# A change to a kernel

A Trainium2 kernel in raw Bass. Each change is traced through the code before it is run; then its result is given, and at the end why.

## The inputs

From the reference program:

~~~python
kernel_name = 'mk_conv_preact_d4_conv_nchw64_r2_196aa5'
~~~

The reference program's inputs, by name, type and shape:

~~~text
x: float32 [4, 32, 64, 64]
L0_conv_W: float32 [1, 1, 9216, 16]
L0_conv_pw: float32 [16, 32, 1, 1]
L0_conv_pb: float32 [16]
L0_conv_cw: float32 [16, 16, 3, 3]
L0_conv_cb: float32 [16]
L1_conv_weights: float32 [32, 32, 9]
L1_conv_tap_offsets: float32 [9, 2]
L2_conv_gk1: float32 [4, 16, 32, 4, 4]
L2_conv_gk2: float32 [4, 1, 16, 1, 1]
L2_conv_w1: float32 [4, 32, 32, 3, 3]
L2_conv_b1: float32 [4, 32]
L2_conv_gamma1: float32 [4, 32]
L2_conv_beta1: float32 [4, 32]
L2_conv_w2: float32 [4, 32, 32, 3, 3]
L2_conv_b2: float32 [4, 32]
L2_conv_gamma2: float32 [4, 32]
L2_conv_beta2: float32 [4, 32]
L3_conv_w1: float32 [10, 32, 32, 3, 3]
L3_conv_w2: float32 [10, 32, 32, 3, 3]
L3_conv_alpha: float32 [10]
L3_conv_bn1_gamma: float32 [32]
L3_conv_bn1_beta: float32 [32]
L3_conv_bn1_mean: float32 [32]
L3_conv_bn1_var: float32 [32]
L3_conv_bn2_gamma: float32 [32]
L3_conv_bn2_beta: float32 [32]
L3_conv_bn2_mean: float32 [32]
L3_conv_bn2_var: float32 [32]
~~~

## The kernel

This version passes the check below. Parts that the changes do not touch are left out, as marked.

~~~python
from contextlib import ExitStack
import concourse.bass as bass
from concourse import mybir
F32 = mybir.dt.float32
F32R = mybir.dt.float32r
I32 = mybir.dt.int32
ALU = mybir.AluOpType
ACT = mybir.ActivationFunctionType
AX = mybir.AxisListType
B, C, H, W = 4, 32, 64, 64
P = B * C
PIX = H * W
E0 = 16
NE = 4
NM = 10
TAPS = 9
PW = W + 2
PH = 68
CH = 512
NCH = PIX // CH
CR = CH // W
EPS = 1e-5
NT = H * PW // P
STRIP_T = 5
SL = STRIP_T * P
S0 = SL + 2 * PW
TIT = 2 * STRIP_T
STEPS = NT // TIT
REST = NT - STEPS * TIT
NDMA = 21
CROWS = 8
REP = H - CROWS + 1
HR = CROWS + 2
CP_ROWS = 7
QR = 16
QROWS = QR + 2
NIMG = PH * PW
NPIX = B * PIX
WIN = 3
FAR = H + 1
FROWS = 2 * FAR + H + 1
FCOLS = 2 * FAR + PW + 1
Z_DIAG = 2
Z_BORDER = Z_DIAG + 1 + 2 * 3 + 1
Z_WEIGHT = Z_BORDER
Z_IMAGE = Z_WEIGHT + 3
Z_LATER = Z_IMAGE + 3
SHARE4_V = [(b, g) for b in range(B) for g in range(4)][:10]
SHARE4_A = [(b, g) for b in range(B) for g in range(4)][10:]
IMG_V = 40
RELU_ROWS = ((8, 16), (16, 24), (24, 32), (32, 40), (6, 8), (40, 48), (48, 56), (56, H - 1))
N_RELU = len(RELU_ROWS)
IDLE_BANKS = (4, 5, 6, 7, 0, 1)
def span(g):
    return max(g - 1, 0), max(1 - g, 0), W - abs(g - 1)
PB, CB, B1, G1, BE1, B2, G2, BE2 = 0, 1, 2, 3, 4, 5, 9, 13
N1G, N1B, N1M, N1V, N2G, N2B, N2M, N2V, AL, DY, DX = 17, 18, 19, 20, 21, 22, 23, 24, 25, 35, 44
NPAR = 53
def build(nc, x, w0, pw, cw, w1, w2a, w2b, w3a, w3b, par, out):
    ctx = ExitStack()
    with ctx:
        cursor = [nc.sbuf_base]
        def sb(name, shape, dt=F32, at=None):
            size = 4
            for n in shape[1:]:
                size *= n
            size = -(-size // 32) * 32
            if at is None:
                at = -(-cursor[0] // 32) * 32
                cursor[0] = at + size
            return nc.alloc_sbuf_tensor_at(name, shape, dt, offset=at), at, at + size
        def sem(name):
            return ctx.enter_context(nc.semaphore(name))
        X = sb("X", [P, PIX])[0]
        U, u_at, _ = sb("U", [P, PIX])
        IMG, img_at, _ = sb("IMG", [P, PH * PW])
        PAR = sb("PAR", [P, NPAR])[0]
        ST = sb("ST", [P, NCH, 6])[0]
        MV = sb("MV", [P, 2])[0]
        VE = sb("VE", [P, 1])[0]
        RS = sb("RS", [P, 1])[0]
        NMR = sb("NMR", [P, 1])[0]
        MHALF = sb("MHALF", [P, C])[0]
        WE = sb("WE", [P, 4, C])[0]
        W1R = sb("W1R", [P, C, TAPS])[0]
        CO = sb("CO", [P, 4, TAPS])[0]
        CX = sb("CX", [P, TAPS])[0]
        XG = sb("XG", [P, 1])[0]
        CT = sb("CT", [P, TAPS])[0]
        OFF = sb("OFF", [P, 4, 2 * TAPS])[0]
        OFI = sb("OFI", [P, 2 * TAPS], I32)[0]
        FARN = sb("FARN", [P, 1], I32)[0]
        FC = sb("FC", [P, 4, TAPS])[0]
        INS = sb("INS", [P, 2])[0]
        WT = sb("WT", [P, C, TAPS])[0]
        SROW = sb("SROW", [P, C])[0]
        AVG = sb("AVG", [P, B, C])[0]
        REPL = sb("REPL", [P, B, C])[0]
        W3E = sb("W3E", [96, 2, 3 * C])[0]
        ONE = sb("ONE", [P, P])[0]
        SDIAG = sb("SDIAG", [P, C])[0]
        ID = sb("ID", [P, P])[0]
        S3 = sb("S3", [P, 8])[0]
        top = cursor[0]
        HI = sb("HI", [P, PH * PW], F32R)[0]
        LO = sb("LO", [P, PH * PW], F32R)[0]
        P1 = sb("P1", [P, PH * PW])[0]
        HS = [sb(f"HS{i}", [P, B, S0], F32R)[0] for i in range(2)]
        LS = [sb(f"LS{i}", [P, B, S0], F32R)[0] for i in range(2)]
        TS = [sb("TS0", [96, B, SL], F32R, at=img_at)[0], sb("TS1", [96, B, SL], F32R, at=u_at)[0]]
        WA = sb("WA", [P, 3, CH], F32R)[0]
        WB = sb("WB", [P, 3, CH], F32R)[0]
        WC = sb("WC", [96, CH], F32R)[0]
        PT, pt_at, _ = sb("PT", [P, 4 * CH + 64])
        RA = sb("RA", [P, 3, CH], at=pt_at)[0]
        PWB = sb("PWB", [P, 2, B, E0])[0]
        CWB = sb("CWB", [P, 6, 2, B, E0])[0]
# ... lines 118 to 120 left out
        PROD = [sb(f"PROD{i}", [P, CH])[0] for i in range(2)]
        RED = [sb(f"RED{i}", [P, P])[0] for i in range(2)]
        assert cursor[0] <= nc.sbuf_usable_end, (cursor[0], nc.sbuf_usable_end)
        hi_end = cursor[0]
        cursor[0] = top
        W2A = sb("W2A", [P, TAPS, NE * C])[0]
        W2B = sb("W2B", [P, TAPS, C])[0]
        W3 = sb("W3", [P, 2, TAPS, C])[0]
        SKF, skf_at, skf_end = sb("SK", [P, B * NIMG])
        SK = SKF[:, :].rearrange("p (b n) -> p b n", b=B)
        HP = sb("HP", [P, B, HR * PW])[0]
        CP = sb("CP", [P, CP_ROWS * PW])[0]
        HQ = sb("HQ", [P, B, QROWS * PW])[0]
        Z = sb("Z", [P, NE, CH])[0]
        Z6 = sb("Z6", [P, NE, W])[0]
        T2 = [sb(f"T2{i}", [P, CH])[0] for i in range(4)]
        ZE = sb("ZE", [P, B])[0]
        EC = sb("EC", [P, NE, H - 7, 2])[0]
        S1 = sb("S1", [P, 5, 6])[0]
        S2 = sb("S2", [P, NE, 3, 6])[0]
        M2 = sb("M2", [P, NE, 2])[0]
        Q2 = sb("Q2", [P, 8, NE])[0]
        OT = [sb(f"OT{i}", [P, CH])[0] for i in range(4)]
        assert cursor[0] <= hi_end
        cursor[0] = skf_at
        RE = [sb(f"RE{i}", [P, B, CH])[0] for i in range(2)]
        cursor[0] = skf_end
        FE = sb("FE", [P, FROWS * PW])[0]
        FS = sb("FS", [P, CR + 1, FCOLS])[0]
        FW = sb("FW", [P, CR + 1, W + 1])[0]
        FB = sb("FB", [P, 4, P])[0]
        assert cursor[0] <= hi_end, (cursor[0], hi_end)
        ps = [ctx.enter_context(nc.psum_tensor(f"ps{i}", [P, CH], F32)) for i in range(8)]
# ... lines 154 to 159 left out
        w3_summed = sem("w3_summed")
        w3_in_sbuf = sem("w3_in_sbuf")
        w3_mixed = sem("w3_mixed")
        pool_step = sem("pool_step")
        vector_step = sem("vector_step")
# ... lines 165 to 198 left out
        bn_input_ready = sem("bn_input_ready")
        bn_power_done = sem("bn_power_done")
        bn2_ready = sem("bn2_ready")
        z_done = sem("z_done")
        conv3_done = sem("conv3_done")
        hidden3_by_vector = sem("hidden3_by_vector")
        hidden3_by_scalar = sem("hidden3_by_scalar")
        halo_by_vector = sem("halo_by_vector")
        halo_by_scalar = sem("halo_by_scalar")
        compact_by_vector = sem("compact_by_vector")
        hidden_by_vector = sem("hidden_by_vector")
        hidden_by_scalar = sem("hidden_by_scalar")
        first_rows_added = sem("first_rows_added")
        z_row6_done = sem("z_row6_done")
        z_by_expert = sem("z_by_expert")
        experts_copied = sem("experts_copied")
        relu_by_vector = sem("relu_by_vector")
        relu_by_scalar = sem("relu_by_scalar")
        experts_summed = sem("experts_summed")
        x3_rows_done = sem("x3_rows_done")
        edge_cols_step = sem("edge_cols_step")
        edge_cols_added = sem("edge_cols_added")
        conv4_done = sem("conv4_done")
        affine4_done = sem("affine4_done")
        out_rows_done = sem("out_rows_done")
        x3_shifted = sem("x3_shifted")
# ... lines 225 to 236 left out
        def rows(ap, r, n, c=1, w=W):
            return ap[:, r * PW:(r + n) * PW].rearrange("p (r c) -> p r c", c=PW)[:, :, c:c + w]
        def para_rows(q, h):
            return PARA[:, 16 * q * PW:16 * (q + 1) * PW].rearrange("p (r h c) -> p r h c", h=2, c=PW)[:, :, h, 0:W]
        def pw_bank(k):
            return ps[(6, 7, 0, 1)[k % 4]]
        def pair_bank(pair):
            return ps[4 + pair % 4][:, 0:2 * P]
        def hidden_rows(b, r, n):
            return HP[:, b, r * PW:(r + n) * PW].rearrange("p (r c) -> p r c", c=PW)[:, :, 1:1 + W]
        def quarter_rows(q, b0, b1, r, n):
            return HQ[32 * q:32 * q + 32, b0:b1, r * PW:(r + n) * PW].rearrange("p b (r c) -> p b r c", c=PW)[:, :, :, 1:1 + W]
        def half_rows(b, h):
            return HQ[:, b, (1 + h * CR) * PW:(1 + (h + 1) * CR) * PW].rearrange("p (r c) -> p r c", c=PW)[:, :, 1:1 + W]
        def relu_px(i):
            r0, r1 = RELU_ROWS[i]
            return r0 * W, (r1 - r0) * W
        def copy_bank(i, b):
            return ps[IDLE_BANKS[(4 * i + b) % len(IDLE_BANKS)]]
        block = ctx.enter_context(nc.Block())
        @block.sync
        def _(sp):
# ... lines 259 to 271 left out
            def stack_hi(s, half, n):
                m = n + 2 * PW
                for b in range(B):
                    for g in range(3):
                        sp.dma_start(HS[half][32 * g:32 * g + 32, b, 0:m].bitcast(F32),
                                     HI[32 * b:32 * b + 32, bass.ds(s * SL + g, m)].bitcast(F32)).then_inc(strip_hi[half], 16)
            def stack_lo(s, half, n):
                m = n + 2 * PW
                for b in range(B):
                    for g, stack in enumerate((HS, LS)):
                        sp.dma_start(stack[half][96:128, b, 0:m].bitcast(F32),
                                     LO[32 * b:32 * b + 32, bass.ds(s * SL + g, m)].bitcast(F32)).then_inc(strip_ready[half], 16)
            def stack_third(s, half, n):
                for b in range(B):
                    for dy in range(3):
                        sp.dma_start(TS[half][32 * dy:32 * dy + 32, b, 0:n].bitcast(F32),
                                     LO[32 * b:32 * b + 32, bass.ds(s * SL + dy * PW + 2, n)].bitcast(F32)).then_inc(strip_ready[half], 16)
            def repeat_hi(half, n, count):
                m = n + 2 * PW
                sp.wait_ge(strip_hi[half], 16 * 12 * count)
                sp.dma_start(LS[half][0:96, :, 0:m].bitcast(F32), HS[half][0:96, :, 0:m].bitcast(F32)).then_inc(strip_ready[half], 16)
# ... lines 293 to 319 left out
            repeat_hi(0, REST * P, STEPS + 1)
            def copy_rows(img, groups, r0, r1, ready):
                n = (r1 - r0 - 1) * PW + W
                for b in range(B):
                    for g in range(groups):
                        a = r0 * PW
                        sp.dma_start(SK[32 * g:32 * g + 32, b, a:a + n], img[32 * b:32 * b + 32, a + g:a + g + n]).then_inc(ready, 16)
            sp.wait_ge(zeroed, Z_IMAGE)
            sp.wait_ge(image_by_vector, 2)
# ... lines 329 to 337 left out
            for n in range(NCH):
                k = 2 * (n % 4) + 1 - n // 4
                sp.wait_ge(out_rows_done, n + 1)
                sp.dma_start(out[:, k * CH:(k + 1) * CH], OT[n % 4][:, :]).then_inc(out_written[n % 4], 16)
            for i in range(4):
                sp.wait_ge(out_written[i], 16 * NCH // 4)
        @block.gpsimd
        def _(gp):
            n = [0]
            def step(ins):
                n[0] += 1
                ins.then_inc(pool_step, 1)
                gp.wait_ge(pool_step, n[0])
# ... lines 351 to 354 left out
            def clear_border(m):
                gp.memset(m[:, 0:PW + 1].bitcast(F32), 0.0).then_inc(zeroed, 1)
                gp.memset(m[:, PW + W + 1:(H + 1) * PW + W + 1].bitcast(F32).rearrange("p (r c) -> p r c", c=PW)[:, :, 0:PW - W], 0.0).then_inc(zeroed, 1)
                gp.memset(m[:, (H + 1) * PW + 1:PH * PW].bitcast(F32), 0.0).then_inc(zeroed, 1)
# ... lines 359 to 365 left out
            def rstd(k):
                gp.wait_ge(var_ready, k)
                gp.tensor_tensor(RS[:, :], VE[:, :], MHALF[:, 0:1], ALU.pow).then_inc(rstd_ready, 1)
                gp.wait_ge(rstd_ready, k)
# ... lines 370 to 416 left out
            for y in range(4):
# ... lines 418 to 422 left out
                step(gp.tensor_tensor(cy, cy, CT[:, :], ALU.add))
                step(gp.tensor_scalar(cy, cy, 0.0, None, ALU.max))
                step(gp.tensor_tensor(cy, cy, CX[:, :], ALU.mult))
            gp.wait_ge(w_l1, 64)
            for y in range(4):
                step(gp.tensor_tensor(WT[:, :, :], W1R[:, :, :], CO[:, y:y + 1, :].broadcast_to([P, C, TAPS]), ALU.mult))
                for k in range(1, TAPS):
                    ins = gp.tensor_tensor(WT[:, :, 0] if k < TAPS - 1 else WE[:, y, :], WT[:, :, 0], WT[:, :, k], ALU.add)
                    step(ins)
            gp.memset(CT[:, :], 0.0).then_inc(w1_mixed, 1)
            gp.wait_ge(w_l3, 32)
            for i, raw in enumerate((WR3, WR3B)):
                eff = W3E[:, i, :]
                step(gp.tensor_scalar(eff, raw[:, 0, :], PAR[0:96, AL:AL + 1], None, ALU.mult))
# ... lines 437 to 440 left out
            step(gp.memset(ONE[:, :], 1.0))
            for i, (g, be, m, v) in enumerate(((N1G, N1B, N1M, N1V), (N2G, N2B, N2M, N2V))):
                sc, sh = S3[:, 2 * i:2 * i + 1], S3[:, 2 * i + 1:2 * i + 2]
                step(gp.tensor_scalar(sc, PAR[:, v:v + 1], 1.0, EPS, ALU.mult, ALU.add))
# ... lines 445 to 451 left out
            def clear_pads(last):
                gp.memset(SK[:, :, 0:PW], 0.0).then_inc(stack_pads_zeroed, 1)
                sk = SK[:, :, PW:19 * PW].rearrange("p b (r c) -> p b r c", c=PW)
                gp.memset(sk[:, :, :, 0:1], 0.0).then_inc(stack_pads_zeroed, 1)
                gp.memset(sk[:, :, :, W - last:W], 0.0).then_inc(stack_pads_zeroed, 1)
            gp.wait_ge(tile_done, 132)
            gp.wait_ge(x1_done, NCH)
            clear_pads(2)
            clear_border(IMG)
            gp.wait_ge(zeroed, Z_IMAGE)
            rstd(2)
            gp.wait_ge(far_known, 1)
            far = gp.value_load(FARN[0:1, 0:1], min_val=0, max_val=1)
            with gp.If(far > 0):
                gp.wait_ge(far_over, 1)
            for m in (CP[:, :], HP[:, :, :], HQ[:, :, :]):
                gp.memset(m, 0.0).then_inc(zeroed, 1)
            rstd(3)
            gp.wait_ge(bn_input_ready, 1)
            gp.tensor_tensor(Q2[:, 7, 1:2], Q2[:, 7, 0:1], MHALF[:, 0:1], ALU.pow).then_inc(bn_power_done, 1)
            gp.wait_ge(bn_input_ready, 4)
            gp.tensor_tensor(Q2[:, 4, :], Q2[:, 3, :], MHALF[:, 0:NE], ALU.pow).then_inc(bn_power_done, 1)
            gp.wait_ge(w3_in_sbuf, 4)
            gp.tensor_tensor(W3[:, 0, :, :], W3[:, 0, :, :], SROW[:, :].rearrange("p (a o) -> p a o", a=1).broadcast_to([P, TAPS, C]),
                             ALU.mult).then_inc(w3_mixed, 1)
            gp.wait_ge(norm2_done, 1)
            gp.wait_ge(z_row6_done, NE)
            edge = lambda m: m[:, 6 * W:(H - 1) * W].rearrange("p (r c) -> p r c", c=W)[:, :, 0:W:W - 1]
            gp.tensor_tensor(EC[:, :, :, :], edge(U).rearrange("p (a r) c -> p a r c", a=1).broadcast_to([P, NE, H - 7, 2]),
                             Z6[:, :, 0:W:W - 1].rearrange("p e (a c) -> p e a c", a=1).broadcast_to([P, NE, H - 7, 2]), ALU.add).then_inc(edge_cols_step, 1)
            gp.wait_ge(edge_cols_step, 1)
            gp.tensor_scalar(EC[:, :, :, :], EC[:, :, :, :], 0.0, None, ALU.max).then_inc(edge_cols_step, 1)
            gp.wait_ge(edge_cols_step, 2)
            gp.tensor_tensor(EC[:, 0:2, :, :], EC[:, 0:2, :, :], EC[:, 2:4, :, :], ALU.add).then_inc(edge_cols_step, 1)
            gp.wait_ge(edge_cols_step, 3)
            gp.tensor_tensor(EC[:, 0, :, :], EC[:, 0, :, :], EC[:, 1, :, :], ALU.add).then_inc(edge_cols_step, 1)
            gp.wait_ge(edge_cols_step, 4)
            gp.tensor_tensor(edge(X), edge(X), EC[:, 0, :, :], ALU.add).then_inc(edge_cols_added, 1)
            for e in range(NE):
                gp.wait_ge(z_done, e + 1)
                gp.tensor_tensor(T2[e][:, 0:6 * W], U[:, 0:6 * W], Z[:, e, 0:6 * W], ALU.add)
                gp.tensor_tensor(T2[e][:, 6 * W:7 * W], U[:, (H - 1) * W:PIX], Z[:, e, 7 * W:8 * W], ALU.add).then_inc(first_rows_added, 1)
            rstd(4)
        @block.scalar
        def _(act):
            act.wait_ge(zeroed, Z_BORDER)
            def hi(k):
                act.wait_ge(norm0_done, k + 1)
                act.activation(rows(HI, 1 + k * CR, CR), U[:, k * CH:(k + 1) * CH].rearrange("p (r c) -> p r c", c=W), ACT.Copy).then_inc(hi_done, 1)
            hi(0)
            hi(1)
            act.wait_ge(w_par, 16)
            for k in range(NCH):
                act.wait_ge(pw_conv_done, k + 1)
                act.activation(rows(P1[0:64, :], 1 + k * CR, CR), pw_bank(k)[0:64, :].rearrange("p (r c) -> p r c", c=W), ACT.Relu,
                               bias=PAR[0:64, PB:PB + 1]).then_inc(p1_lower_done, 1)
                if k + 2 < NCH:
# ... lines 509 to 517 left out
            for pair in range(2):
# ... lines 519 to 521 left out
                act.activation(P1[:, g * P:(g + n) * P], pair_bank(pair)[:, 0:n * P], ACT.Copy).then_inc(block0_in_sbuf, 1)
            def norm(out_ap, k0, k1, p=slice(0, P), c0=0, c1=W):
                return act.activation(out_ap, X[p, k0 * W:k1 * W].rearrange("p (r c) -> p r c", c=W)[:, :, c0:c1], ACT.Identity,
                                      bias=NMR[p, 0:1], scale=RS[p, 0:1])
            def image_and_stack(base, first_rows, share, own):
# ... lines 527 to 529 left out
                act.wait_ge(stack_pads_zeroed, 3)
                for n, (r0, r1) in enumerate(((0, first_rows), (first_rows, first_rows + CR))):
                    for b, g in share:
                        pixel0, col0, width = span(g)
                        ins = norm(SK[32 * g:32 * g + 32, b, (1 + r0) * PW:(1 + r1) * PW].rearrange("p (r c) -> p r c", c=PW)[:, :, col0:col0 + width],
                                   r0, r1, slice(32 * b, 32 * b + 32), pixel0, pixel0 + width)
                    ins.then_inc(own, 1)
                    if n == 0:
                        norm(rows(IMG, 1 + 7 * CR, CR), 7 * CR, 8 * CR).then_inc(image_by_scalar, 1)
            image_and_stack(1, CR + 2, SHARE4_A, stack1_by_scalar)
            act.wait_ge(coef_ready, 2)
            act.wait_ge(zeroed, Z_LATER)
            act.activation(U[:, :], X[:, :], ACT.Identity, bias=NMR[:, 0:1], scale=RS[:, 0:1]).then_inc(norm2_done, 1)
            act.wait_ge(w3_summed, 1)
            for x in range(3):
                act.activation(W3[:, :, 3 * x:3 * x + 3, :], ps[4 + x][:, 0:6 * C].rearrange("p (i t o) -> p i t o", i=2, o=C), ACT.Copy).then_inc(w3_in_sbuf, 1)
            act.activation(SROW[:, :], ps[4][:, 6 * C:7 * C], ACT.Copy).then_inc(w3_in_sbuf, 1)
            act.wait_ge(bn1_ready, 1)
            for b in (1, 3):
                act.activation(hidden_rows(b, 1, 5), ps[b][:, 0:5 * W].rearrange("p (r c) -> p r c", c=W), ACT.Relu, bias=Q2[:, 7, 3:4],
                               scale=Q2[:, 7, 2:3]).then_inc(hidden_by_scalar, 1)
            act.wait_ge(bn2_ready, 1)
            for e in range(NE):
                act.wait_ge(z_row6_done, e + 1)
                act.activation(Z[:, e, :], ps[e][:, :], ACT.Identity, bias=Q2[:, 6, e:e + 1], scale=Q2[:, 5, e:e + 1]).then_inc(z_done, 1)
            act.wait_ge(z_by_expert, 1)
            for i in range(N_RELU):
                _, m = relu_px(i)
                if i >= 2:
                    act.wait_ge(experts_summed, i - 1)
                for b in range(1, B):
                    act.wait_ge(experts_copied, B * i + b + 1)
                    act.activation(RE[i % 2][:, b, 0:m], copy_bank(i, b)[:, 0:m], ACT.Relu, bias=ZE[:, b:b + 1]).then_inc(relu_by_scalar, 1)
            act.wait_ge(coef_ready, 3)
            norm(rows(IMG, 1 + IMG_V, H - IMG_V), IMG_V, H).then_inc(image_by_scalar, 1)
            act.wait_ge(w3_mixed, 1)
            act.wait_ge(image_by_vector, 4)
            act.wait_ge(image_by_scalar, 4)
            act.activation(X[:, :], X[:, :], ACT.Identity, bias=S3[:, 3:4]).then_inc(x3_shifted, 1)
            for h in range(2):
                act.wait_ge(conv3_done, h + 1)
                for b in range(2):
                    act.activation(half_rows(b, h), ps[4 * h + b][:, :].rearrange("p (r c) -> p r c", c=W), ACT.Relu,
                                   bias=S3[:, 1:2]).then_inc(hidden3_by_scalar, 1)
                act.wait_ge(hidden3_by_scalar, 2 * h + 2)
                for q in range(3):
                    if h == 0:
                        act.activation(quarter_rows(q, 0, 2, QR + 1, 1), quarter_rows(q + 1, 0, 2, 1, 1), ACT.Copy).then_inc(halo_by_scalar, 1)
                    else:
                        act.activation(quarter_rows(q + 1, 0, 2, 0, 1), quarter_rows(q, 0, 2, QR, 1), ACT.Copy).then_inc(halo_by_scalar, 1)
        @block.tensor
        def _(pe):
            pe.wait_ge(w_pw, 64)
            for k in range(NCH):
                pe.wait_ge(norm0_done, k + 1)
                if k >= 4:
                    pe.wait_ge(p1_lower_done, k - 3)
                    pe.wait_ge(p1_upper_done, k - 3)
                pe.matmul(pw_bank(k)[:, :], PWB[:, :, :, :], U[:, k * CH:(k + 1) * CH], start=True, stop=True).then_inc(pw_conv_done, 1)
            pe.wait_ge(w_cw, 16 * 6 * B)
            for q in range(4):
# ... lines 591 to 602 left out
            for q in range(5):
                pe.wait_ge(para_even_done, min(q + 1, 4))
                pe.wait_ge(para_odd_done, min(q + 1, 4))
                if q >= 2:
                    pe.wait_ge(pt_in_sbuf, q - 1)
                for t in range(8 if q < 4 else 1):
                    a = (8 * q + t) * P
                    ins = pe.transpose(ps[6 + q % 2][:, t * 64:(t + 1) * 64], PARA[:, a:a + P], ID[0:64, 0:64])
                ins.then_inc(pt_done, 1)
            def tile(half, t, b):
                px = lambda s, off, k=P: s[half][0:k, b, off + t * P:off + (t + 1) * P]
                for dy in range(3):
                    pe.matmul(ps[b][:, :], px(HS, dy * PW), WA[:, dy, :], start=(dy == 0), stop=False)
                    pe.matmul(ps[b][:, :], px(LS, dy * PW), WB[:, dy, :], start=False, stop=False)
                pe.matmul(ps[b][:, :], px(TS, 0, 96), WC[:, :], start=False, stop=True).then_inc(tile_done, 1)
            def back(j, g, it=0):
                pe.wait_ge(sum_done, 4 * g + 4)
                first = isinstance(it, int) and it == 0
                if j == 8:
                    pe.wait_ge(block0_in_sbuf, STRIP_T * it + 1)
                elif j == 0 and not first:
                    pe.wait_ge(block0_in_sbuf, STRIP_T * it)
                elif j % 2 == 0 and not first:
                    pe.wait_ge(block0_in_sbuf, STRIP_T * (it - 1) + j // 2 + 1)
                pe.transpose(pair_bank(j // 2)[:, j % 2 * P:(j % 2 + 1) * P], RED[j % 2][:, :], ID[:, :]).then_inc(sums_transposed, 1)
# ... lines 628 to 647 left out
            def conv(k, wt, slots, done):
                for y in range(slots):
                    for b in range(B):
                        ins = pe.matmul(ps[k % 4][32 * b:32 * b + 32, :], wt(y), rows(SK[:, b, :], k * CR + y, CR, 0),
                                        start=(y == 0), stop=(y == slots - 1))
                ins.then_inc(done, 1)
            def engine_rows(k, ev, ea):
                if k < 2:
                    pe.wait_ge(ev, k + 1)
                    pe.wait_ge(ea, k + 1)
# ... lines 658 to 682 left out
            for t in range(TAPS):
                for b in range(B):
                    p = slice(32 * b, 32 * b + 32)
                    ins = pe.matmul(ps[b][:, 0:5 * W], W2A[p, t, :], rows(CP[p, :], t % 3, 5, t // 3), start=(t == 0), stop=(t == TAPS - 1))
            ins.then_inc(masked_conv1_done, 1)
            pe.wait_ge(hidden_by_vector, 3)
            pe.wait_ge(hidden_by_scalar, 2)
            for t in range(TAPS):
                for e in range(NE):
                    p = slice(32 * e, 32 * e + 32)
                    for b in range(B):
                        ins = pe.matmul(ps[e][32 * b:32 * b + 32, :], W2B[p, t, :], rows(HP[p, b, :], t % 3, CROWS, t // 3),
                                        start=(t == 0), stop=(t == TAPS - 1))
            ins.then_inc(masked_conv2_done, 1)
            for i, q in ((0, 0), (1, 2)):
                pe.wait_ge(bn_input_ready, 2 + i)
                pe.matmul(ps[4][:, 8 * i:8 * i + NE], AVG[:, :, :], Q2[:, q, :], start=True, stop=True).then_inc(averaged, 1)
            pe.wait_ge(bn_input_ready, 4)
            pe.wait_ge(norm2_done, 1)
            def copy_experts(i):
                a, m = relu_px(i)
                for b in range(B):
                    use = 4 * i + b - len(IDLE_BANKS)
                    if use >= 0 and use % B == 0:
                        pe.wait_ge(relu_by_vector, use // B + 1)
                    elif use >= 0:
                        pe.wait_ge(relu_by_scalar, use // B * (B - 1) + use % B)
                    p = slice(32 * b, 32 * b + 32)
                    pe.matmul(copy_bank(i, b)[:, 0:m], REPL[p, :, :], U[p, a:a + m], start=True, stop=True).then_inc(experts_copied, 1)
            copy_experts(0)
            pe.wait_ge(z_row6_done, NE)
            pe.wait_ge(z_done, NE)
            for i in range(N_RELU):
                if i + 1 < N_RELU:
                    copy_experts(i + 1)
                _, m = relu_px(i)
                pe.wait_ge(relu_by_vector, i + 1)
                pe.wait_ge(relu_by_scalar, (B - 1) * (i + 1))
                if i >= 2:
                    pe.wait_ge(x3_rows_done, i - 1)
                for b in range(B):
                    ins = pe.matmul(ps[2 + i % 2][32 * b:32 * b + 32, 0:m], REPL[:, 0, :], RE[i % 2][:, b, 0:m], start=True, stop=True)
                ins.then_inc(experts_summed, 1)
            pe.wait_ge(x3_rows_done, N_RELU)
            pe.wait_ge(w3_mixed, 1)
            pe.wait_ge(image_by_vector, 4)
            pe.wait_ge(image_by_scalar, 4)
            for h in range(2):
                for t in range(TAPS):
                    for b in range(B):
                        p = slice(32 * b, 32 * b + 32)
                        for q in range(4):
                            ins = pe.matmul(ps[4 * h + b][32 * q:32 * q + 32, :], W3[p, 0, t, :], rows(IMG[p, :], QR * q + CR * h + t % 3, CR, t // 3),
                                            start=(t == 0), stop=(t == TAPS - 1))
                ins.then_inc(conv3_done, 1)
            pe.wait_ge(hidden3_by_vector, 4)
            pe.wait_ge(hidden3_by_scalar, 4)
            for n in range(2):
# ... lines 741 to 743 left out
                for t in range(TAPS):
                    for q in range(4):
                        p = slice(32 * q, 32 * q + 32)
                        for b in range(B):
                            ins = pe.matmul(ps[4 * n + q][32 * b:32 * b + 32, :], W3[p, 1, t, :], rows(HQ[p, b, :], CR * h + t % 3, CR, t // 3),
                                            start=(t == 0), stop=(t == TAPS - 1))
                ins.then_inc(conv4_done, 1)
        @block.vector
        def _(ve):
            n = [0]
            def step(ins):
                n[0] += 1
                ins.then_inc(vector_step, 1)
                ve.wait_ge(vector_step, n[0])
            def coefs(k):
                step(ve.bn_aggr(MV[:, :], ST[:, :, :]))
                ve.tensor_scalar(VE[:, :], MV[:, 1:2], EPS, None, ALU.add).then_inc(var_ready, 1)
                ve.wait_ge(rstd_ready, k)
                ins = ve.scalar_tensor_tensor(NMR[:, :], MV[:, 0:1], -1.0, RS[:, :], ALU.mult, ALU.mult)
                if k > 1:
                    ins.then_inc(coef_ready, 1)
# ... lines 765 to 770 left out
            for k in range(NCH):
                ve.tensor_scalar(U[:, k * CH:(k + 1) * CH], X[:, k * CH:(k + 1) * CH], MV[:, 0:1], RS[:, 0:1], ALU.subtract, ALU.mult).then_inc(norm0_done, 1)
            ve.wait_ge(w_par, 16)
            for k in range(NCH):
                ve.wait_ge(pw_conv_done, k + 1)
                ve.tensor_scalar(rows(P1[64:128, :], k * CR, CR), pw_bank(k)[64:128, :].rearrange("p (r c) -> p r c", c=W),
                                 PAR[64:128, PB:PB + 1], 0.0, ALU.add, ALU.max).then_inc(p1_upper_done, 1)
            ve.wait_ge(w_main, 64)
            ve.tensor_copy(WA[:, :, :], RA[:, :, :]).then_inc(w0_split, 1)
# ... lines 780 to 790 left out
            for q in range(5):
                ve.wait_ge(pt_done, q + 1)
                n_pt = CH if q < 4 else 64
                ve.tensor_copy(PT[:, q * CH:q * CH + n_pt], ps[6 + q % 2][:, 0:n_pt]).then_inc(pt_in_sbuf, 1)
            ve.wait_ge(pt_in_sbuf, 5)
            def reduce(j, b, m):
                ve.wait_ge(product_done, m + 1)
                ve.tensor_reduce(RED[j % 2][:, 32 * b:32 * b + 32], PROD[b % 2][:, :].rearrange("p (o e) -> p o e", e=E0), AX.X, ALU.add).then_inc(sum_done, 1)
            def finish_chunk(k):
                ve.wait_ge(block0_in_sbuf, 2 * k + 3)
                xs = X[:, bass.ds(k * CH, CH)].rearrange("p (r c) -> p r c", c=W)
                d = P1[:, bass.ds(k * (CR * PW), CR * PW)].rearrange("p (r c) -> p r c", c=PW)[:, :, 0:W]
                ve.tensor_tensor(xs, d, xs, ALU.add).then_inc(x1_done, 1)
                ve.wait_ge(x1_done, k + 1)
                ve.bn_stats(ST[:, bass.ds(k, 1), :], xs).then_inc(stats1_done, 1)
            def product(b, g):
                m = 4 * g + b
                ve.wait_ge(tile_done, m + 1)
                if not isinstance(m, int) or m >= 2:
                    ve.wait_ge(sum_done, m - 1)
                para = PT[:, bass.ds(g * (B * E0) + b * E0, E0)]
                ve.tensor_tensor(PROD[b % 2][:, :].rearrange("p (o e) -> p o e", e=E0), ps[b][:, :].rearrange("p (o e) -> p o e", e=E0),
                                 para.rearrange("p (a e) -> p a e", a=1).broadcast_to([P, C, E0]), ALU.mult).then_inc(product_done, 1)
            def block0(it, tiles, finish, first=False):
                for j in range(tiles):
# ... lines 816 to 832 left out
            ve.wait_ge(stats1_done, NCH)
            def norm(out_ap, k0, k1, p=slice(0, P), c0=0, c1=W):
                return ve.tensor_scalar(out_ap, X[p, k0 * W:k1 * W].rearrange("p (r c) -> p r c", c=W)[:, :, c0:c1],
                                        MV[p, 0:1], RS[p, 0:1], ALU.subtract, ALU.mult)
            def image_and_stack(first_rows, share, own):
                for k in (2, 4):
                    norm(rows(IMG, 1 + k * CR, CR), k * CR, (k + 1) * CR).then_inc(image_by_vector, 1)
                ve.wait_ge(stack_pads_zeroed, 3)
                for n, (r0, r1) in enumerate(((0, first_rows), (first_rows, first_rows + CR))):
                    for b, g in share:
                        pixel0, col0, width = span(g)
                        ins = norm(SK[32 * g:32 * g + 32, b, (1 + r0) * PW:(1 + r1) * PW].rearrange("p (r c) -> p r c", c=PW)[:, :, col0:col0 + width],
                                   r0, r1, slice(32 * b, 32 * b + 32), pixel0, pixel0 + width)
                    ins.then_inc(own, 1)
                    if n == 0:
                        norm(rows(IMG, 1 + 6 * CR, CR), 6 * CR, 7 * CR).then_inc(image_by_vector, 1)
# ... lines 849 to 897 left out
            for b in range(B):
                ins = ve.bn_stats(S1[:, b, :], ps[b][:, 0:5 * W])
            step(ins)
            step(ve.bn_aggr(M2[:, 0, :], S1[:, :, :]))
            ve.tensor_scalar(Q2[:, 7, 0:1], M2[:, 0, 1:2], EPS, None, ALU.add).then_inc(bn_input_ready, 1)
            step(ve.tensor_tensor(M2[:, 1, 0:1], M2[:, 0, 0:1], PAR[:, B1:B1 + 1], ALU.add))
            step(ve.tensor_tensor(M2[:, 1, 1:2], PAR[:, B1:B1 + 1], M2[:, 1, 0:1], ALU.subtract))
            ve.wait_ge(bn_power_done, 1)
            step(ve.tensor_tensor(Q2[:, 7, 2:3], Q2[:, 7, 1:2], PAR[:, G1:G1 + 1], ALU.mult))
            ve.scalar_tensor_tensor(Q2[:, 7, 3:4], M2[:, 1, 1:2], Q2[:, 7, 2:3], PAR[:, BE1:BE1 + 1], ALU.mult, ALU.add).then_inc(bn1_ready, 1)
            ve.wait_ge(bn1_ready, 1)
            for b in (0, 2):
                step(ve.tensor_scalar(hidden_rows(b, 1, 5), ps[b][:, 0:5 * W].rearrange("p (r c) -> p r c", c=W), Q2[:, 7, 2:3], Q2[:, 7, 3:4],
                                      ALU.mult, ALU.add))
                ve.tensor_scalar(hidden_rows(b, 1, 5), hidden_rows(b, 1, 5), 0.0, None, ALU.max).then_inc(hidden_by_vector, 1)
            ve.tensor_scalar(HP[:, :, 6 * PW:9 * PW].rearrange("p b (r c) -> p b r c", c=PW)[:, :, :, 1:1 + W],
                             Q2[:, 7, 3:4].rearrange("p (a b c) -> p a b c", a=1, b=1).broadcast_to([P, B, 3, W]), 0.0, None, ALU.max).then_inc(hidden_by_vector, 1)
            ve.wait_ge(masked_conv2_done, 1)
            for e in range(NE):
                ve.bn_stats(S2[:, e, 0, :], ps[e][:, 0:6 * W])
                ve.bn_stats(S2[:, e, 1, :], ps[e][:, 6 * W:7 * W])
                ins = ve.bn_stats(S2[:, e, 2, :], ps[e][:, 7 * W:8 * W])
            step(ins)
            for i in (0, 2, 3, 5):
# ... lines 922 to 925 left out
            step(ins)
            ve.tensor_copy(Q2[:, 0, :], M2[:, :, 0]).then_inc(bn_input_ready, 1)
            ve.wait_ge(averaged, 1)
            step(ve.tensor_copy(Q2[:, 1, :], ps[4][:, 0:NE]))
            step(ve.tensor_tensor(Q2[:, 2, :], Q2[:, 0, :], Q2[:, 1, :], ALU.subtract))
            step(ve.tensor_tensor(Q2[:, 2, :], Q2[:, 2, :], Q2[:, 2, :], ALU.mult))
            ve.tensor_tensor(Q2[:, 2, :], Q2[:, 2, :], M2[:, :, 1], ALU.add).then_inc(bn_input_ready, 1)
            ve.wait_ge(averaged, 2)
            ve.tensor_scalar(Q2[:, 3, :], ps[4][:, 8:8 + NE], EPS, None, ALU.add).then_inc(bn_input_ready, 1)
            step(ve.tensor_tensor(Q2[:, 1, :], Q2[:, 1, :], PAR[:, B2:B2 + NE], ALU.add))
            step(ve.tensor_tensor(Q2[:, 1, :], PAR[:, B2:B2 + NE], Q2[:, 1, :], ALU.subtract))
            ve.wait_ge(bn_power_done, 2)
            step(ve.tensor_tensor(Q2[:, 5, :], Q2[:, 4, :], PAR[:, G2:G2 + NE], ALU.mult))
            step(ve.tensor_tensor(Q2[:, 6, :], Q2[:, 1, :], Q2[:, 5, :], ALU.mult))
            ve.tensor_tensor(Q2[:, 6, :], Q2[:, 6, :], PAR[:, BE2:BE2 + NE], ALU.add).then_inc(bn2_ready, 1)
            ve.wait_ge(bn2_ready, 1)
            for e in range(NE):
                ins = ve.tensor_scalar(Z6[:, e, :], ps[e][:, 6 * W:7 * W], Q2[:, 5, e:e + 1], Q2[:, 6, e:e + 1], ALU.mult, ALU.add).then_inc(z_row6_done, 1)
            ve.wait_ge(z_row6_done, NE)
            for b in range(B):
                for e in range(NE):
                    ins = ve.tensor_copy(ZE[32 * e:32 * e + 32, b:b + 1], Z6[32 * b:32 * b + 32, e, 1:2])
            ins.then_inc(z_by_expert, 1)
            ve.wait_ge(z_by_expert, 1)
            def relu_share(i):
                _, m = relu_px(i)
                ve.wait_ge(experts_copied, B * i + 1)
                if i >= 2:
                    ve.wait_ge(experts_summed, i - 1)
                ve.tensor_scalar(RE[i % 2][:, 0, 0:m], copy_bank(i, 0)[:, 0:m], ZE[:, 0:1], 0.0, ALU.add, ALU.max).then_inc(relu_by_vector, 1)
            def rows_of_edge(e):
                ve.wait_ge(first_rows_added, e + 1)
                for a, m, t0 in ((0, 6 * W, 0), ((H - 1) * W, W, 6 * W)):
                    ins = ve.scalar_tensor_tensor(X[:, a:a + m], T2[e][:, t0:t0 + m], 0.0, X[:, a:a + m], ALU.max, ALU.add)
                step(ins)
            relu_share(0)
            for i in range(N_RELU):
                r0, r1 = RELU_ROWS[i]
                if i + 1 < N_RELU:
                    relu_share(i + 1)
                inner = lambda m, n: m.rearrange("p (r c) -> p r c", c=W)[:, 0:n, 1:W - 1]
                ve.wait_ge(experts_summed, i + 1)
                xs = inner(X[:, r0 * W:r1 * W], r1 - r0)
                ve.tensor_tensor(xs, inner(ps[2 + i % 2][:, 0:(r1 - r0) * W], r1 - r0), xs, ALU.add).then_inc(x3_rows_done, 1)
                if i == 2:
                    ve.wait_ge(edge_cols_added, 1)
                if i in (3, 5):
                    for e in range(i - 3, i - 1):
                        rows_of_edge(e)
                if i == 2:
                    ready = (1, 2)
                elif i == 6:
                    ready = (0, 5, 6)
                else:
                    ready = {3: (3,), 4: (4,), 7: (7,)}.get(i, ())
                if ready:
                    ve.wait_ge(x3_rows_done, i + 1)
                for k in ready:
                    ins = ve.bn_stats(ST[:, k, :], X[:, k * CH:(k + 1) * CH])
            step(ins)
            coefs(4)
            norm(rows(IMG, 1, IMG_V), 0, IMG_V).then_inc(image_by_vector, 1)
            ve.wait_ge(w3_mixed, 1)
            for h in range(2):
                ve.wait_ge(conv3_done, h + 1)
                for b in range(2, 4):
                    ve.tensor_scalar(half_rows(b, h), ps[4 * h + b][:, :].rearrange("p (r c) -> p r c", c=W), S3[:, 1:2], 0.0,
                                     ALU.add, ALU.max).then_inc(hidden3_by_vector, 1)
                ve.wait_ge(hidden3_by_vector, 2 * h + 2)
                for q in range(3):
                    if h == 0:
                        ve.tensor_copy(quarter_rows(q, 2, 4, QR + 1, 1), quarter_rows(q + 1, 2, 4, 1, 1)).then_inc(halo_by_vector, 1)
                    else:
                        ve.tensor_copy(quarter_rows(q + 1, 2, 4, 0, 1), quarter_rows(q, 2, 4, QR, 1)).then_inc(halo_by_vector, 1)
            ve.wait_ge(image_by_vector, 4)
            ve.wait_ge(image_by_scalar, 4)
            ve.wait_ge(x3_shifted, 1)
            for n in range(NCH):
                k = 2 * (n % 4) + 1 - n // 4
                ve.wait_ge(conv4_done, n // 4 + 1)
                ve.scalar_tensor_tensor(T2[n % 4][:, :].rearrange("p (r c) -> p r c", c=W), ps[n][:, :].rearrange("p (r c) -> p r c", c=W),
                                        S3[:, 2:3], rows(IMG, 1 + k * CR, CR), ALU.mult, ALU.add).then_inc(affine4_done, 1)
                ve.wait_ge(affine4_done, n + 1)
                if n >= 4:
                    ve.wait_ge(out_written[n % 4], 16 * (n // 4))
                ve.scalar_tensor_tensor(OT[n % 4][:, :], T2[n % 4][:, :], S3[:, 4:5], X[:, k * CH:(k + 1) * CH], ALU.max, ALU.add).then_inc(out_rows_done, 1)
def kernel(**inputs):
    import numpy as np
# ... lines 1014 to 1016 left out
    col = lambda a: np.tile(a, P // a.size).reshape(P, 1)
    row = lambda a: np.broadcast_to(a.reshape(1, -1), (P, a.size))
    eo = lambda a: np.tile(a.T, (B, 1))
    par = np.concatenate(
# ... lines 1021 to 1025 left out
    arrays = {
        'x': g['x'].reshape(P, PIX),
        'w0': g['L0_conv_W'].reshape(C, C, TAPS, E0).transpose(2, 1, 0, 3).reshape(TAPS, C, C * E0),
        'pw': np.broadcast_to(g['L0_conv_pw'].reshape(E0, C).T[:, None, :], (C, 2, E0)),
        'cw': g['L0_conv_cw'].transpose(1, 2, 3, 0),
        'w1': g['L1_conv_weights'].transpose(1, 0, 2),
# ... lines 1032 to 1038 left out
    ins, args = {}, []
    for name, a in arrays.items():
        ins['in_' + name] = np.ascontiguousarray(a)
        args.append(nc.dram_tensor('in_' + name, a.shape, F32, kind="ExternalInput").ap())
    args.append(nc.dram_tensor("out_x", (P, PIX), F32, kind="ExternalOutput").ap())
# ... lines 1044 to 1047 left out
~~~

## The check

Each version is built for the chip and then run in the instruction-level simulator with its race detector on. The run must end, and the outputs must be finite and agree with the reference within bounds. A version can fail by a data race, a semaphore race, a deadlock, NaN or inf, wrong values, a read of memory that it has not written, or a refusal by the build. The simulator fills memory that was never written with NaN and refuses most reads of bytes that still belong to an earlier tile.

## Change 1, to the kernel above

~~~diff
--- before.py
+++ after.py
@@ -48,8 +48,9 @@
 SHARE4_V = [(b, g) for b in range(B) for g in range(4)][:10]
 SHARE4_A = [(b, g) for b in range(B) for g in range(4)][10:]
 IMG_V = 40
-RELU_ROWS = ((8, 16), (16, 24), (24, 32), (32, 40), (6, 8), (40, 48), (48, 56), (56, H - 1))
+RELU_ROWS = ((8, 16), (16, 24), (24, 32), (32, 40), (40, 48), (48, 56), (56, H - 1), (6, 8))
 N_RELU = len(RELU_ROWS)
+Z_ORDER = (2, 3, 0, 1)
 IDLE_BANKS = (4, 5, 6, 7, 0, 1)
 def span(g):
     return max(g - 1, 0), max(1 - g, 0), W - abs(g - 1)
@@ -132,7 +133,6 @@
         CP = sb("CP", [P, CP_ROWS * PW])[0]
         HQ = sb("HQ", [P, B, QROWS * PW])[0]
         Z = sb("Z", [P, NE, CH])[0]
-        Z6 = sb("Z6", [P, NE, W])[0]
         T2 = [sb(f"T2{i}", [P, CH])[0] for i in range(4)]
         ZE = sb("ZE", [P, B])[0]
         EC = sb("EC", [P, NE, H - 7, 2])[0]
@@ -208,8 +208,10 @@
         compact_by_vector = sem("compact_by_vector")
         hidden_by_vector = sem("hidden_by_vector")
         hidden_by_scalar = sem("hidden_by_scalar")
-        first_rows_added = sem("first_rows_added")
-        z_row6_done = sem("z_row6_done")
+        edge_rows_step = sem("edge_rows_step")
+        edge_rows_relu = sem("edge_rows_relu")
+        edge_sum_step = sem("edge_sum_step")
+        edge_rows_added = sem("edge_rows_added")
         z_by_expert = sem("z_by_expert")
         experts_copied = sem("experts_copied")
         relu_by_vector = sem("relu_by_vector")
@@ -467,18 +469,24 @@
             for m in (CP[:, :], HP[:, :, :], HQ[:, :, :]):
                 gp.memset(m, 0.0).then_inc(zeroed, 1)
             rstd(3)
+            gp.wait_ge(w3_in_sbuf, 4)
+            gp.tensor_tensor(W3[:, 0, :, :], W3[:, 0, :, :], SROW[:, :].rearrange("p (a o) -> p a o", a=1).broadcast_to([P, TAPS, C]),
+                             ALU.mult).then_inc(w3_mixed, 1)
             gp.wait_ge(bn_input_ready, 1)
             gp.tensor_tensor(Q2[:, 7, 1:2], Q2[:, 7, 0:1], MHALF[:, 0:1], ALU.pow).then_inc(bn_power_done, 1)
             gp.wait_ge(bn_input_ready, 4)
             gp.tensor_tensor(Q2[:, 4, :], Q2[:, 3, :], MHALF[:, 0:NE], ALU.pow).then_inc(bn_power_done, 1)
-            gp.wait_ge(w3_in_sbuf, 4)
-            gp.tensor_tensor(W3[:, 0, :, :], W3[:, 0, :, :], SROW[:, :].rearrange("p (a o) -> p a o", a=1).broadcast_to([P, TAPS, C]),
-                             ALU.mult).then_inc(w3_mixed, 1)
             gp.wait_ge(norm2_done, 1)
-            gp.wait_ge(z_row6_done, NE)
             edge = lambda m: m[:, 6 * W:(H - 1) * W].rearrange("p (r c) -> p r c", c=W)[:, :, 0:W:W - 1]
+            def edge_rows(n):
+                e = Z_ORDER[n]
+                gp.wait_ge(z_done, n + 1)
+                gp.tensor_tensor(T2[e][:, 0:6 * W], U[:, 0:6 * W], Z[:, e, 0:6 * W], ALU.add)
+                gp.tensor_tensor(T2[e][:, 6 * W:7 * W], U[:, (H - 1) * W:PIX], Z[:, e, 7 * W:8 * W], ALU.add).then_inc(edge_rows_step, 1)
+            edge_rows(0)
+            gp.wait_ge(z_done, NE)
             gp.tensor_tensor(EC[:, :, :, :], edge(U).rearrange("p (a r) c -> p a r c", a=1).broadcast_to([P, NE, H - 7, 2]),
-                             Z6[:, :, 0:W:W - 1].rearrange("p e (a c) -> p e a c", a=1).broadcast_to([P, NE, H - 7, 2]), ALU.add).then_inc(edge_cols_step, 1)
+                             Z[:, :, 6 * W:7 * W:W - 1].rearrange("p e (a c) -> p e a c", a=1).broadcast_to([P, NE, H - 7, 2]), ALU.add).then_inc(edge_cols_step, 1)
             gp.wait_ge(edge_cols_step, 1)
             gp.tensor_scalar(EC[:, :, :, :], EC[:, :, :, :], 0.0, None, ALU.max).then_inc(edge_cols_step, 1)
             gp.wait_ge(edge_cols_step, 2)
@@ -487,10 +495,17 @@
             gp.tensor_tensor(EC[:, 0, :, :], EC[:, 0, :, :], EC[:, 1, :, :], ALU.add).then_inc(edge_cols_step, 1)
             gp.wait_ge(edge_cols_step, 4)
             gp.tensor_tensor(edge(X), edge(X), EC[:, 0, :, :], ALU.add).then_inc(edge_cols_added, 1)
-            for e in range(NE):
-                gp.wait_ge(z_done, e + 1)
-                gp.tensor_tensor(T2[e][:, 0:6 * W], U[:, 0:6 * W], Z[:, e, 0:6 * W], ALU.add)
-                gp.tensor_tensor(T2[e][:, 6 * W:7 * W], U[:, (H - 1) * W:PIX], Z[:, e, 7 * W:8 * W], ALU.add).then_inc(first_rows_added, 1)
+            for e in range(1, NE):
+                edge_rows(e)
+            gp.wait_ge(edge_rows_relu, 2)
+            gp.tensor_tensor(T2[2][:, 0:7 * W], T2[2][:, 0:7 * W], T2[3][:, 0:7 * W], ALU.add).then_inc(edge_sum_step, 1)
+            gp.wait_ge(edge_rows_relu, 4)
+            gp.tensor_tensor(T2[0][:, 0:7 * W], T2[0][:, 0:7 * W], T2[1][:, 0:7 * W], ALU.add).then_inc(edge_sum_step, 1)
+            gp.wait_ge(edge_sum_step, 2)
+            gp.tensor_tensor(T2[0][:, 0:7 * W], T2[0][:, 0:7 * W], T2[2][:, 0:7 * W], ALU.add).then_inc(edge_sum_step, 1)
+            gp.wait_ge(edge_sum_step, 3)
+            gp.tensor_tensor(X[:, 0:6 * W], X[:, 0:6 * W], T2[0][:, 0:6 * W], ALU.add).then_inc(edge_rows_added, 1)
+            gp.tensor_tensor(X[:, (H - 1) * W:PIX], X[:, (H - 1) * W:PIX], T2[0][:, 6 * W:7 * W], ALU.add).then_inc(edge_rows_added, 1)
             rstd(4)
         @block.scalar
         def _(act):
@@ -549,17 +564,22 @@
                 act.activation(hidden_rows(b, 1, 5), ps[b][:, 0:5 * W].rearrange("p (r c) -> p r c", c=W), ACT.Relu, bias=Q2[:, 7, 3:4],
                                scale=Q2[:, 7, 2:3]).then_inc(hidden_by_scalar, 1)
             act.wait_ge(bn2_ready, 1)
-            for e in range(NE):
-                act.wait_ge(z_row6_done, e + 1)
+            for n, e in enumerate(Z_ORDER):
+                if n >= 2:
+                    act.wait_ge(z_by_expert, n - 1)
                 act.activation(Z[:, e, :], ps[e][:, :], ACT.Identity, bias=Q2[:, 6, e:e + 1], scale=Q2[:, 5, e:e + 1]).then_inc(z_done, 1)
-            act.wait_ge(z_by_expert, 1)
             for i in range(N_RELU):
                 _, m = relu_px(i)
+                if i == 0:
+                    act.wait_ge(z_by_expert, NE)
                 if i >= 2:
                     act.wait_ge(experts_summed, i - 1)
                 for b in range(1, B):
                     act.wait_ge(experts_copied, B * i + b + 1)
                     act.activation(RE[i % 2][:, b, 0:m], copy_bank(i, b)[:, 0:m], ACT.Relu, bias=ZE[:, b:b + 1]).then_inc(relu_by_scalar, 1)
+                if 1 <= i <= NE:
+                    act.wait_ge(edge_rows_step, i)
+                    act.activation(T2[Z_ORDER[i - 1]][:, 0:7 * W], T2[Z_ORDER[i - 1]][:, 0:7 * W], ACT.Relu).then_inc(edge_rows_relu, 1)
             act.wait_ge(coef_ready, 3)
             norm(rows(IMG, 1 + IMG_V, H - IMG_V), IMG_V, H).then_inc(image_by_scalar, 1)
             act.wait_ge(w3_mixed, 1)
@@ -710,7 +730,7 @@
                     p = slice(32 * b, 32 * b + 32)
                     pe.matmul(copy_bank(i, b)[:, 0:m], REPL[p, :, :], U[p, a:a + m], start=True, stop=True).then_inc(experts_copied, 1)
             copy_experts(0)
-            pe.wait_ge(z_row6_done, NE)
+            pe.wait_ge(z_by_expert, NE)
             pe.wait_ge(z_done, NE)
             for i in range(N_RELU):
                 if i + 1 < N_RELU:
@@ -940,48 +960,42 @@
             ve.tensor_tensor(Q2[:, 6, :], Q2[:, 6, :], PAR[:, BE2:BE2 + NE], ALU.add).then_inc(bn2_ready, 1)
             ve.wait_ge(bn2_ready, 1)
             for e in range(NE):
-                ins = ve.tensor_scalar(Z6[:, e, :], ps[e][:, 6 * W:7 * W], Q2[:, 5, e:e + 1], Q2[:, 6, e:e + 1], ALU.mult, ALU.add).then_inc(z_row6_done, 1)
-            ve.wait_ge(z_row6_done, NE)
-            for b in range(B):
-                for e in range(NE):
-                    ins = ve.tensor_copy(ZE[32 * e:32 * e + 32, b:b + 1], Z6[32 * b:32 * b + 32, e, 1:2])
-            ins.then_inc(z_by_expert, 1)
-            ve.wait_ge(z_by_expert, 1)
+                if e >= 2:
+                    ve.wait_ge(z_done, e - 1)
+                for b in range(B):
+                    p = slice(32 * b, 32 * b + 32)
+                    ins = ve.tensor_scalar(ZE[32 * e:32 * e + 32, b:b + 1], ps[e][p, 6 * W + 1:6 * W + 2], Q2[p, 5, e:e + 1], Q2[p, 6, e:e + 1],
+                                           ALU.mult, ALU.add)
+                ins.then_inc(z_by_expert, 1)
+            ve.wait_ge(z_by_expert, NE)
             def relu_share(i):
                 _, m = relu_px(i)
                 ve.wait_ge(experts_copied, B * i + 1)
                 if i >= 2:
                     ve.wait_ge(experts_summed, i - 1)
                 ve.tensor_scalar(RE[i % 2][:, 0, 0:m], copy_bank(i, 0)[:, 0:m], ZE[:, 0:1], 0.0, ALU.add, ALU.max).then_inc(relu_by_vector, 1)
-            def rows_of_edge(e):
-                ve.wait_ge(first_rows_added, e + 1)
-                for a, m, t0 in ((0, 6 * W, 0), ((H - 1) * W, W, 6 * W)):
-                    ins = ve.scalar_tensor_tensor(X[:, a:a + m], T2[e][:, t0:t0 + m], 0.0, X[:, a:a + m], ALU.max, ALU.add)
-                step(ins)
+            def stats3(k):
+                return ve.bn_stats(ST[:, k, :], X[:, k * CH:(k + 1) * CH])
             relu_share(0)
             for i in range(N_RELU):
                 r0, r1 = RELU_ROWS[i]
                 if i + 1 < N_RELU:
                     relu_share(i + 1)
+                if i == 3:
+                    ve.wait_ge(edge_cols_added, 1)
+                if i >= 3:
+                    ve.wait_ge(x3_rows_done, i - 1)
+                    stats3(i - 2)
                 inner = lambda m, n: m.rearrange("p (r c) -> p r c", c=W)[:, 0:n, 1:W - 1]
                 ve.wait_ge(experts_summed, i + 1)
                 xs = inner(X[:, r0 * W:r1 * W], r1 - r0)
                 ve.tensor_tensor(xs, inner(ps[2 + i % 2][:, 0:(r1 - r0) * W], r1 - r0), xs, ALU.add).then_inc(x3_rows_done, 1)
-                if i == 2:
-                    ve.wait_ge(edge_cols_added, 1)
-                if i in (3, 5):
-                    for e in range(i - 3, i - 1):
-                        rows_of_edge(e)
-                if i == 2:
-                    ready = (1, 2)
-                elif i == 6:
-                    ready = (0, 5, 6)
-                else:
-                    ready = {3: (3,), 4: (4,), 7: (7,)}.get(i, ())
-                if ready:
-                    ve.wait_ge(x3_rows_done, i + 1)
-                for k in ready:
-                    ins = ve.bn_stats(ST[:, k, :], X[:, k * CH:(k + 1) * CH])
+            ve.wait_ge(x3_rows_done, N_RELU - 1)
+            stats3(N_RELU - 2)
+            ve.wait_ge(edge_rows_added, 2)
+            stats3(N_RELU - 1)
+            ve.wait_ge(x3_rows_done, N_RELU)
+            ins = stats3(0)
             step(ins)
             coefs(4)
             norm(rows(IMG, 1, IMG_V), 0, IMG_V).then_inc(image_by_vector, 1)
~~~

### Trace

1. Hunks in order.
- Constants: `RELU_ROWS` moves (6, 8) to the end; `Z_ORDER = (2, 3, 0, 1)` is new.
- SBUF: `Z6` (1024 bytes per partition) goes, so `T2`, `ZE`, `EC` and later tiles shift down.
- Semaphores: `first_rows_added` and `z_row6_done` go; `edge_rows_step`, `edge_rows_relu`, `edge_sum_step`, `edge_rows_added` come.
- gpsimd: the W3 multiply moves ahead of both power ops; edge rows go in `Z_ORDER`; EC reads `Z`; a T2 sum tree and two adds into X are new.
- scalar: Z is made in `Z_ORDER` with `z_by_expert` waits; in-place Relu on T2 is added in the relu loop.
- tensor: one wait becomes `z_by_expert` at NE.
- vector: ZE is computed straight from `ps[e]`; `rows_of_edge` goes; bn_stats calls are rescheduled as `stats3`.

2. Does the earlier W3 multiply deadlock? Pool now needs `w3_in_sbuf` 4 before `bn_power_done` 1. ScalarE supplies it after `act.wait_ge(w3_summed, 1)`, ahead of its `bn1_ready` wait. The sum lands in ps[4..6], so TensorE makes it. The producing line is left out, but no line is left out between `masked_conv1_done` and the `hidden_by_scalar` wait, and ScalarE cannot supply that hidden before `w3_summed`. So TensorE issues the sum before `masked_conv1_done`. Nothing there can depend on `bn_power_done`, which itself needs `bn_input_ready` 1, hence masked conv 1. Pool's `rstd(3)` stays earlier. No cycle. The reader in conv3 still has `pe.wait_ge(w3_mixed, 1)`.

3. Banks 0 to 3 are shared by VectorE (ZE) and ScalarE (Z). The Trainium skill states that two engines on one bank and quadrant collide, reads included.
- VectorE e=0, 1 reads ps[0], ps[1] unguarded; ScalarE n=0, 1 reads ps[2], ps[3]. Disjoint.
- ScalarE n=2 (ps[0]) waits `z_by_expert` 1; n=3 (ps[1]) waits 2.
- VectorE e=2 (ps[2]) waits `z_done` 1, and the first Z is e=2; e=3 waits 2, and the second is e=3.
Each side's first two trips need nothing from the other, so no cycle and no collision. Earlier VectorE bn_stats reads lie before `bn2_ready`.

4. Is the new ZE instruction legal and equal in value? Input is `ps[e][p, 6 * W + 1:6 * W + 2]`, one PSUM tensor; both pointer scalars are Q2 on the same partitions p, same dtype; output starts at 32e. There are not two SBUF tensor inputs, so the hang condition in the Trainium skill for VectorE is not met. Column 385 is row 6, column 1, the old `Z6[..., 1:2]`; scale Q2[5] and shift Q2[6] match. The increment is on the last of four b; VectorE's queue is strict FIFO, and the readers wait for `z_by_expert` NE on VectorE, ScalarE (i == 0) and through data on TensorE. Q2 is ordered by `ve.wait_ge(bn2_ready, 1)`.

5. TensorE: `copy_experts(0)` uses banks 4 to 7. `copy_experts(1)` uses 0, 1, 4, 5 and comes after `z_by_expert` NE and `z_done` NE, so all reads of banks 0 to 3 have ended. Sums go to ps[2 + i % 2] after the same waits. The reuse waits inside the loops count by i, not by row range. Lengths are now 512 for i=0..5, 448 for i=6, 128 for i=7, and every reader slices by the same `relu_px` or `RELU_ROWS` entry.

6. EC reads `Z[:, :, 6 * W:7 * W:W - 1]`: columns 384 and 447, two elements, like Z6's 0 and 63. `gp.wait_ge(z_done, NE)` precedes it, so Z is written.

7. T2 chain. Pool `edge_rows(n)` waits `z_done` n+1, which is when `Z_ORDER[n]` is ready, and writes 0:384 and 384:448. The step increment sits on the second write; each Q7 core runs its shares in order, and that increment needs all cores done. ScalarE at i=1..4 waits `edge_rows_step` i and relus `T2[Z_ORDER[i - 1]]`: T2[2], T2[3], T2[0], T2[1]. Pool then waits `edge_rows_relu` 2 and sums 2+3, waits 4 and sums 0+1, waits `edge_sum_step` 2 for the final sum, and 3 before X. Every cross-instruction Pool read has a semaphore. All indices agree.

8. Can ScalarE stall Pool and Pool stall ScalarE? Pool issues all four edge_rows before it waits for a relu; between them only EC steps, which depend on Pool and `z_done`. ScalarE's i=4 waits therefore complete. VectorE at i=3 waits `edge_cols_added`, which needs no relu progress. No deadlock.

9. X writers. Pool now adds rows 0..5 and row 63; VectorE adds columns 1..62 of rows 6..62; Pool's edge covers columns 0 and 63 of rows 6..62. These are disjoint. Older readers of X on VectorE and ScalarE precede `bn2_ready` and `z_done`, which Pool has awaited.

10. Stats. At i=3, `edge_cols_added` is awaited, `x3_rows_done` 2 is awaited, and chunk 1 is rows 8..15, entry 0. At i=5, count 4 covers chunk 3, entry 2. At i=7, count 6 covers chunk 5, entry 4. After the loop, count 7 covers chunk 6 (entry 5) and the inner part of chunk 7 (entry 6, rows 56..62). `edge_rows_added` 2 supplies row 63 before chunk 7. Chunk 0 needs rows 0..5 (the same wait) and rows 6, 7, entry 7, with count 8. All eight slots of ST are written once; `step(ins)` precedes bn_aggr.

11. Later reuse. VectorE's final T2 writes follow its own `edge_rows_added` 2 wait, after Pool's last reads and, through Pool, ScalarE's relus. ScalarE's shift of X follows `coef_ready` 3, which VectorE raises after that wait. Removing Z6 only lowers addresses; Pool waits `far_over` when FE was used, before it proceeds to this phase, so the shifted T2 and EC are still behind FE's use.

12. Numbers: relu per expert, then the sum, then X; the old order added each relu to X. Only fp32 rounding differs. No printed line still names Z6 or the two removed semaphores.

13. Nothing found fails. The riskiest access is the two-sided read of ps[0..3], closed by `act.wait_ge(z_by_expert, n - 1)` and `ve.wait_ge(z_done, e - 1)` under `Z_ORDER`; next is Pool's write of X rows 0..5 and 63, closed by `ve.wait_ge(edge_rows_added, 2)`. The forecast is a pass, with residual doubt in the left-out lines.

Verdict before the run: it passes the check (chance of passing: 88 in 100).

### Result

The version passed the check. It also gave the right result on a Trainium2 chip.

## Why change 1 passed

A near version failed with a data race:

~~~text
PsumBankConflict: PSUM bank conflict (core 0): Activation READ(ps0) and the earlier DVE READ(ps0) both use PSUM bank 0, partitions 32-63, and nothing orders them: the earlier instruction is DVE instruction #417 and engine Activation is only synchronized with DVE instructions through #416.
[cut]
~~~

From that version to this one (the hunks that bear on the fault; 3 others are left out):

~~~diff
--- before.py
+++ after.py
@@ -51,4 +51,5 @@
 RELU_ROWS = ((8, 16), (16, 24), (24, 32), (32, 40), (40, 48), (48, 56), (56, H - 1), (6, 8))
 N_RELU = len(RELU_ROWS)
+Z_ORDER = (2, 3, 0, 1)
 IDLE_BANKS = (4, 5, 6, 7, 0, 1)
 def span(g):
@@ -563,18 +565,20 @@
                                scale=Q2[:, 7, 2:3]).then_inc(hidden_by_scalar, 1)
             act.wait_ge(bn2_ready, 1)
-            for e in range(NE):
+            for n, e in enumerate(Z_ORDER):
+                if n >= 2:
+                    act.wait_ge(z_by_expert, n - 1)
                 act.activation(Z[:, e, :], ps[e][:, :], ACT.Identity, bias=Q2[:, 6, e:e + 1], scale=Q2[:, 5, e:e + 1]).then_inc(z_done, 1)
             for i in range(N_RELU):
                 _, m = relu_px(i)
+                if i == 0:
+                    act.wait_ge(z_by_expert, NE)
                 if i >= 2:
                     act.wait_ge(experts_summed, i - 1)
                 for b in range(1, B):
-                    if i == 0:
-                        act.wait_ge(z_by_expert, b)
                     act.wait_ge(experts_copied, B * i + b + 1)
                     act.activation(RE[i % 2][:, b, 0:m], copy_bank(i, b)[:, 0:m], ACT.Relu, bias=ZE[:, b:b + 1]).then_inc(relu_by_scalar, 1)
                 if 1 <= i <= NE:
                     act.wait_ge(edge_rows_step, i)
-                    act.activation(T2[i - 1][:, 0:7 * W], T2[i - 1][:, 0:7 * W], ACT.Relu).then_inc(edge_rows_relu, 1)
+                    act.activation(T2[Z_ORDER[i - 1]][:, 0:7 * W], T2[Z_ORDER[i - 1]][:, 0:7 * W], ACT.Relu).then_inc(edge_rows_relu, 1)
             act.wait_ge(coef_ready, 3)
             norm(rows(IMG, 1 + IMG_V, H - IMG_V), IMG_V, H).then_inc(image_by_scalar, 1)
@@ -956,11 +960,13 @@
             ve.tensor_tensor(Q2[:, 6, :], Q2[:, 6, :], PAR[:, BE2:BE2 + NE], ALU.add).then_inc(bn2_ready, 1)
             ve.wait_ge(bn2_ready, 1)
-            for b in (1, 2, 3, 0):
-                p = slice(32 * b, 32 * b + 32)
-                for e in range(NE):
+            for e in range(NE):
+                if e >= 2:
+                    ve.wait_ge(z_done, e - 1)
+                for b in range(B):
+                    p = slice(32 * b, 32 * b + 32)
                     ins = ve.tensor_scalar(ZE[32 * e:32 * e + 32, b:b + 1], ps[e][p, 6 * W + 1:6 * W + 2], Q2[p, 5, e:e + 1], Q2[p, 6, e:e + 1],
                                            ALU.mult, ALU.add)
                 ins.then_inc(z_by_expert, 1)
-            ve.wait_ge(z_by_expert, B)
+            ve.wait_ge(z_by_expert, NE)
             def relu_share(i):
                 _, m = relu_px(i)
~~~

The easiest place to break is the pair of unlike readers of banks 0 to 3. VectorE now computes `ZE` straight from `ps[e]`, while ScalarE reads the same `ps[e]` into `Z`. The PSUM skill page gives the deciding rule: two engines on one bank and quadrant at once collide, reads against reads included.

The near version ran `for b in (1, 2, 3, 0)` outermost on VectorE, while ScalarE began at `ps[0]` with only the `bn2_ready` wait. Its message names the result: Activation READ(ps0) against DVE READ(ps0), partitions 32-63. That matches b = 1, e = 0, likely the first `ZE` read (#417), with #416 likely the instruction that raised `bn2_ready`.

The passing version starts the engines on different banks. VectorE takes 0 and 1 while ScalarE, under `Z_ORDER = (2, 3, 0, 1)`, takes 2 and 3. They then swap under `act.wait_ge(z_by_expert, n - 1)` and `ve.wait_ge(z_done, e - 1)`. `z_by_expert` rises once per bank, after its four b reads; in the near version it rose once per b. Neither side's first two trips wait on the other, so the swap cannot deadlock.

In the kernel before the change, `act.wait_ge(z_row6_done, e + 1)` kept ScalarE behind VectorE's `Z6` read of each bank, and the `bn_stats` reads came before `bn2_ready`.

The trace in hindsight. The forecast was right. Step 3 decided it, naming the collision and both waits that close it. Step 4 is false in one clause: the readers wait "through data on TensorE". TensorE reads no `ZE`, and its wait is the explicit `pe.wait_ge(z_by_expert, NE)`, which step 5 uses correctly. Recounted and right: copy banks 0, 1, 4, 5 at i = 1; lengths 512, 448, 128; the eight `ST` slots; EC columns 384 and 447. Step 2 had to infer where the W3 sum is issued, since that TensorE line is left out, and step 11 rested on the left-out `far_over` lines. The result settles both doubts for the simulated run, and the separate chip run gave the right result.

To carry over. When a change makes two engines read the same PSUM banks and quadrants, check bank by bank that a wait orders each pair, reads against reads included, and that each semaphore count means the whole bank has been read.
